# A change to a kernel

A Trainium2 kernel in Tile for eight cores. Each change is traced through the code before it is run; then its result is given, and at the end why.

## The inputs

From the reference program:

~~~python
kernel_name = 'mk_cond_seq_d1_seqx_r2_a3c5b6'
~~~

The reference program's inputs, by name, type and shape, before any split over the cores:

~~~text
x: bfloat16 [2, 2048, 576]
cond_1152: bfloat16 [2, 576]
L0_cond_w_mod: bfloat16 [576, 3456]
L0_cond_b_mod: bfloat16 [3456]
L0_cond_w_qkv: bfloat16 [576, 1728]
L0_cond_b_qkv: bfloat16 [1728]
L0_cond_g_q: bfloat16 [36]
L0_cond_g_k: bfloat16 [36]
L0_cond_w_proj: bfloat16 [576, 576]
L0_cond_b_proj: bfloat16 [576]
L0_cond_w1: bfloat16 [576, 2304]
L0_cond_b1: bfloat16 [2304]
L0_cond_w2: bfloat16 [2304, 576]
L0_cond_b2: bfloat16 [576]
~~~

## The kernel

This version passes the check below.

~~~python
import concourse.bass as bass
import concourse.tile as tile
from concourse import mybir
from concourse.kernels.custom_comms import mesh
from concourse.masks import make_identity
BF = mybir.dt.bfloat16
F32 = mybir.dt.float32
AF = mybir.ActivationFunctionType
ALU = mybir.AluOpType
AX = mybir.AxisListType
GROUP = [list(range(8))]
EPS = 1e-6
H = 576
NT = 16
NS = 9
def input_shard_spec():
    return {}
def kernel(tc, ins, outs):
    nc = tc.nc
    x = ins["x"]
    cond = ins["cond_1152"]
    w_mod, b_mod = ins["L0_cond_w_mod"], ins["L0_cond_b_mod"]
    w_qkv, b_qkv = ins["L0_cond_w_qkv"], ins["L0_cond_b_qkv"]
    g_q, g_k = ins["L0_cond_g_q"], ins["L0_cond_g_k"]
    w_proj, b_proj = ins["L0_cond_w_proj"], ins["L0_cond_b_proj"]
    w1, b1 = ins["L0_cond_w1"], ins["L0_cond_b1"]
    w2, b2 = ins["L0_cond_w2"], ins["L0_cond_b2"]
    out = outs[0]
    pid = nc.sync.partition_id()
    bq = pid // 4
    hg = pid & 3
    from collections import deque
    from contextlib import ExitStack
    es = ExitStack()
    cst = es.enter_context(tc.sbuf_pool(name="cst", bufs=1))
    wk = es.enter_context(tc.sbuf_pool(name="wk", bufs=2))
    pp1 = es.enter_context(tc.sbuf_pool(name="pp1", bufs=1))
    ov = es.enter_context(tc.sbuf_pool(name="ov", bufs=1))
    dr = es.enter_context(tc.tile_pool(name="dr", bufs=2, space=bass.MemoryType.DRAM))
    epool = es.enter_context(tc.sbuf_pool(name="ep", bufs=19))
    ps_s = es.enter_context(tc.psum_pool(name="ps_s", bufs=2))
    ps_av = es.enter_context(tc.psum_pool(name="ps_av", bufs=1))
    ps_bg = es.enter_context(tc.psum_pool(name="ps_bg", bufs=2))
    es.enter_context(tc.manual_schedule(engines={mybir.EngineType.PE, mybir.EngineType.Activation, mybir.EngineType.DVE}))
    def bg_f32(cols=512):
        return ps_bg.tile([128, cols], F32, name="bg")
    def bg_bf():
        return ps_bg.tile([128, 1024], BF, name="bg")
    nc.scalar.preload_act_table_set("natural_log_exp_and_others")
    c3 = cst.tile([3, H], BF, name="c3")
    nc.sync.dma_start(out=c3[0:2, :], in_=cond[:, :])
    nc.sync.dma_start(out=c3[2:3, :], in_=cond[bass.ds(bq, 1), :])
    wma = ov.tile([128, 5, 2 * H], BF, name="wma", offset=0)
    bmrow = cst.tile([1, 6 * H], BF, name="bmrow")
    nc.scalar.dma_start(out=wma[:, 0:4, :], in_=w_mod[0:512, 0 : 2 * H].rearrange("(k p) c -> p k c", p=128))
    nc.scalar.dma_start(out=wma[0:64, 4, :], in_=w_mod[512:576, 0 : 2 * H])
    nc.gpsimd.dma_start(out=bmrow[:, :], in_=b_mod[:].unsqueeze(0))
    xt = ov.tile([128, NT, H], BF, name="xt", offset=20736)
    xT = ov.tile([128, 5, 2048], BF, name="xT", offset=43776)
    def load_x(t0, t1):
        nc.sync.dma_start(
            out=xt[:, t0:t1, :],
            in_=x[bass.ds(bq, 1), t0 * 128 : t1 * 128, :].rearrange("o (t p) f -> p (o t) f", p=128),
        )
    def load_xT(a, b):
        for k in range(5):
            f0 = k * 128 if k < 4 else H - 128
            nc.sync.dma_start_transpose(
                out=xT[:, k, a:b], in_=x[bass.ds(bq, 1), a:b, f0 : f0 + 128].rearrange("o t f -> (o t) f")
            )
    wraw = ov.tile([128, 5, 432], BF, name="wraw", offset=11520)
    brow = cst.tile([1, 432], BF, name="brow")
    for part in range(3):
        cs = slice(part * 144, part * 144 + 144)
        src = bass.ds(hg * 144 + part * H, 144)
        nc.sync.dma_start(out=wraw[:, 0:4, cs], in_=w_qkv[0:512, src].rearrange("(k p) c -> p k c", p=128))
        nc.sync.dma_start(out=wraw[64:128, 4, cs], in_=w_qkv[512:576, src])
    load_x(0, 4)
    load_xT(0, 1024)
    nc.sync.dma_start(
        out=brow[:, :].rearrange("o (t c) -> o t c", t=3),
        in_=b_qkv[:].rearrange("(o t c) -> o t c", o=1, t=3)[:, :, bass.ds(hg * 144, 144)],
    )
    load_x(4, 8)
    load_xT(1024, 2048)
    load_x(8, 16)
    nc.gpsimd.memset(wraw[0:64, 4, :], 0.0)
    gg = cst.tile([128, 2], BF, name="gg")
    nc.gpsimd.memset(gg[:], 1.0)
    ident = cst.tile([128, 128], BF, name="ident")
    make_identity(nc, ident[:])
    ones = cst.tile([128, 128], BF, name="ones")
    nc.gpsimd.memset(ones[:], 1.0)
    mhalf = cst.tile([128, 16], F32, name="mhalf")
    nc.gpsimd.memset(mhalf[:], -0.5)
    vaug = cst.tile([128, NT, 4, 37], BF, name="vaug")
    nc.gpsimd.memset(vaug[:, :, :, 36:37], 1.0)
    qns = []
    for i in range(4):
        q = cst.tile([128, 2, 8, 64], BF, name=f"qn{i}")
        nc.gpsimd.memset(q[:], 0.0)
        nc.gpsimd.memset(q[:, :, 4:8, 36:37], 1.0)
        qns.append(q)
    for half in range(2):
        nc.gpsimd.dma_start(out=gg[half * 64 : half * 64 + 36, 0:1], in_=g_q[:].unsqueeze(1))
        nc.gpsimd.dma_start(out=gg[half * 64 : half * 64 + 36, 1:2], in_=g_k[:].unsqueeze(1))
    epsv = cst.tile([128, 1], F32, name="epsv")
    nc.gpsimd.memset(epsv[:], EPS)
    eps36 = cst.tile([128, 1], F32, name="eps36")
    nc.gpsimd.memset(eps36[:], 36.0 * EPS)
    gvec = cst.tile([128, 1], F32, name="gvec")
    nc.gpsimd.memset(gvec[:], 1.0)
    def rsqrt(t, src, eps):
        nc.scalar.activation(t, src, AF.Ln, bias=eps[:])
        nc.scalar.activation(t, t, AF.Exp, scale=-0.5)
    for half in range(2):
        sl = slice(half * 64, half * 64 + 36)
        nc.gpsimd.tensor_tensor(out=gvec[sl], in0=gg[sl, 0:1], in1=gg[sl, 1:2], op=ALU.mult)
        nc.gpsimd.tensor_scalar(out=gvec[sl], in0=gvec[sl], scalar1=6.0, scalar2=None, op0=ALU.mult)
    KP = [128, 128, 128, 128, 64]
    pc = bg_bf()
    for k in range(5):
        nc.tensor.transpose(pc[0 : KP[k], k * 4 : k * 4 + 3], c3[0:3, k * 128 : k * 128 + KP[k]], ident[0:3, 0:3])
    cT = cst.tile([128, 5, 4], F32, name="cT")
    eT = cst.tile([128, 5, 4], F32, name="eT")
    siluT = cst.tile([128, 5, 4], BF, name="siluT")
    siluM = cst.tile([128, 5, 128], BF, name="siluM")
    nc.vector.memset(cT[:], 0.0)
    nc.vector.tensor_copy(cT[:, 0:4, 0:3], pc[:, 0:16].rearrange("p (k j) -> p k j", j=4)[:, :, 0:3])
    nc.vector.tensor_copy(cT[0:64, 4, 0:3], pc[0:64, 16:19])
    nc.scalar.activation(eT[:], cT[:], AF.Exp, scale=-1.0)
    nc.vector.tensor_scalar(out=eT[:], in0=eT[:], scalar1=1.0, scalar2=None, op0=ALU.add)
    nc.vector.reciprocal(out=eT[:], in_=eT[:])
    nc.vector.tensor_tensor(out=siluT[:], in0=cT[:], in1=eT[:], op=ALU.mult)
    wc = cst.tile([128, 5, 432], BF, name="wc")
    wmean = cst.tile([128, 5, 8], F32, name="wmean")
    nc.vector.tensor_reduce(
        out=wmean[:], in_=wraw[:, :, 0:288].rearrange("p s (h d) -> p s h d", d=36), axis=AX.X, op=ALU.add
    )
    nc.vector.tensor_scalar(out=wmean[:], in0=wmean[:], scalar1=-1.0 / 36.0, scalar2=None, op0=ALU.mult)
    for s in range(5):
        nc.gpsimd.tensor_tensor(
            out=wc[:, s, 0:288].rearrange("p (h d) -> p h d", d=36),
            in0=wraw[:, s, 0:288].rearrange("p (h d) -> p h d", d=36),
            in1=wmean[:, s, :].unsqueeze(2).to_broadcast([128, 8, 36]),
            op=ALU.add,
        )
    nc.vector.tensor_copy(wc[:, :, 288:432], wraw[:, :, 288:432])
    rst = cst.tile([128, NT], F32, name="rst")
    smv = cst.tile([128, NT, 2], F32, name="smv")
    def stats(t0, t1):
        for t in range(t0, t1):
            st = wk.tile([128, 2, 6], F32, name="st")
            for hf in range(2):
                nc.vector.bn_stats(out=st[:, hf, :], in_=xt[:, t, hf * 288 : hf * 288 + 288])
            nc.vector.bn_aggr(out=smv[:, t, :], in_=st[:, :, :])
    def stats_r(t0, t1):
        rsqrt(rst[:, t0:t1], smv[:, t0:t1, 1], epsv)
    pm = bg_f32()
    def mod_col(v):
        for s in range(5):
            f0 = s * 128 if s < 4 else H - 128
            j = v * 5 + s
            ws = slice(v * H + f0, v * H + f0 + 128)
            for k in range(6):
                nc.tensor.matmul(
                    pm[:, j : j + 1],
                    lhsT=wma[0 : KP[k], k, ws] if k < 5 else bmrow[0:1, ws],
                    rhs=siluT[0 : KP[k], k, 2:3] if k < 5 else ones[0:1, 0:1],
                    start=(k == 0),
                    stop=(k == 5),
                    skip_group_check=True,
                )
    mod_col(1)
    mod_col(0)
    sc1 = cst.tile([128, 5], F32, name="sc1")
    shb = cst.tile([128, 5], F32, name="shb")
    ssM = cst.tile([128, 2, 5, 128], BF, name="ssM")
    stats(0, 4)
    stats_r(0, 4)
    nc.vector.tensor_scalar(out=sc1[:], in0=pm[:, 5:10], scalar1=1.0, scalar2=None, op0=ALU.add)
    nc.vector.tensor_copy(ssM[:, 0, :, :], sc1[:].unsqueeze(2).to_broadcast([128, 5, 128]))
    nc.vector.tensor_copy(shb[:], pm[:, 0:5])
    pcs = bg_f32()
    for s in range(5):
        nc.tensor.matmul(pcs[:, 0:432], lhsT=ssM[:, 0, s, :], rhs=wc[:, s, :], start=(s == 0), stop=(s == 4))
    ncs = cst.tile([128, 432], F32, name="ncs")
    nc.vector.tensor_copy(ssM[:, 1, :, :], shb[:].unsqueeze(2).to_broadcast([128, 5, 128]))
    nc.vector.tensor_scalar(out=ncs[:], in0=pcs[:, 0:432], scalar1=-1.0 / H, scalar2=None, op0=ALU.mult)
    pb = bg_f32()
    for s in range(5):
        nc.tensor.matmul(pb[:, 0:432], lhsT=ssM[:, 1, s, :], rhs=wc[:, s, :], start=(s == 0), stop=False)
    nc.tensor.matmul(pb[:, 0:432], lhsT=ones[0:1, :], rhs=brow[0:1, :], start=False, stop=True)
    wq = cst.tile([128, 5, 432], BF, name="wq")
    nc.gpsimd.memset(wq[0:64, 4, :], 0.0)
    for s in range(4):
        nc.vector.scalar_tensor_tensor(
            out=wq[:, s, :], in0=wc[:, s, :], scalar=sc1[:, s : s + 1], in1=ncs[:], op0=ALU.mult, op1=ALU.add
        )
    wsc = cst.tile([128, 432], F32, name="wsc")
    hi = slice(64, 128)
    nc.gpsimd.tensor_scalar(out=wsc[hi], in0=wc[hi, 4, :], scalar1=sc1[hi, 4:5], scalar2=None, op0=ALU.mult)
    nc.gpsimd.tensor_tensor(out=wq[hi, 4, :], in0=wsc[hi], in1=ncs[hi], op=ALU.add)
    bias = cst.tile([128, 432], F32, name="bias")
    bmean = cst.tile([128, 8], F32, name="bmean")
    nc.vector.tensor_copy(bias[:], pb[:, 0:432])
    nc.vector.tensor_reduce(
        out=bmean[:], in_=bias[:, 0:288].rearrange("p (h d) -> p h d", d=36), axis=AX.X, op=ALU.add
    )
    nc.vector.tensor_scalar(out=bmean[:], in0=bmean[:], scalar1=-1.0 / 36.0, scalar2=None, op0=ALU.mult)
    nc.vector.tensor_tensor(
        out=bias[:, 0:288].rearrange("p (h d) -> p h d", d=36),
        in0=bias[:, 0:288].rearrange("p (h d) -> p h d", d=36),
        in1=bmean[:].unsqueeze(2).to_broadcast([128, 8, 36]),
        op=ALU.add,
    )
    for b in range(2):
        nc.gpsimd.tensor_copy(
            siluM[:, :, b * 64 : b * 64 + 64], siluT[:, :, b : b + 1].to_broadcast([128, 5, 64])
        )
    qT = cst.tile([128, 2, 2048], BF, name="qT")
    kT = cst.tile([128, 2, 2048], BF, name="kT")
    qks, sss = {}, {}
    def qkv_a(m):
        qk = wk.tile([128, 2, 288], BF, name="qk", bufs=4)
        for u in range(2):
            t = 2 * m + u
            pq = bg_f32()
            for s in range(5):
                nc.tensor.matmul(
                    pq[:, 0:432],
                    lhsT=xT[:, s, t * 128 : t * 128 + 128],
                    rhs=wq[:, s, :],
                    start=(s == 0),
                    stop=(s == 4),
                )
            nc.vector.scalar_tensor_tensor(
                out=qk[:, u, :],
                in0=pq[:, 0:288],
                scalar=rst[:, t : t + 1],
                in1=bias[:, 0:288],
                op0=ALU.mult,
                op1=ALU.add,
            )
            nc.scalar.activation(
                vaug[:, t, :, 0:36],
                pq[:, 288:432].rearrange("p (h d) -> p h d", d=36),
                AF.Copy,
                scale=rst[:, t : t + 1],
            )
        sq = wk.tile([128, 2, 288], BF, name="sq")
        nc.gpsimd.tensor_tensor(out=sq[:], in0=qk[:], in1=qk[:], op=ALU.mult)
        qks[m] = (qk, sq)
    def qkv_b(m):
        qk, sq = qks[m]
        ss = wk.tile([128, 16], F32, name="ss")
        nc.vector.tensor_reduce(
            out=ss[:], in_=sq[:].rearrange("p u (h d) -> p (u h) d", d=36), axis=AX.X, op=ALU.add
        )
        rsqrt(ss[:], ss[:], eps36)
        sss[m] = ss
    def qkv_c(m):
        qk, sq = qks[m]
        nc.vector.tensor_tensor(
            out=qns[m % 4][:].rearrange("p u h e -> p (u h) e")[:, :, 0:36],
            in0=qk[:].rearrange("p u (h d) -> p (u h) d", d=36),
            in1=sss[m][:].unsqueeze(2).to_broadcast([128, 16, 36]),
            op=ALU.mult,
        )
    def qkt(m):
        qn = qns[m % 4]
        pt = bg_bf()
        for u in range(2):
            for g in range(4):
                nc.tensor.transpose(
                    pt[:, (g * 2 + u) * 128 : (g * 2 + u) * 128 + 128],
                    qn[:, u, 2 * g : 2 * g + 2, :].rearrange("p h e -> p (h e)"),
                    ident[:],
                )
        tok = slice(m * 256, m * 256 + 256)
        nc.vector.tensor_scalar(
            out=qT[:, :, tok],
            in0=pt[:, 0:512].rearrange("p (g t) -> p g t", g=2),
            scalar1=gvec[:],
            scalar2=None,
            op0=ALU.mult,
        )
        nc.scalar.activation(kT[:, :, tok], pt[:, 512:1024].rearrange("p (g t) -> p g t", g=2), AF.Copy)
    w1s = ov.tile([128, 10, 9 * 128], BF, name="w1s", offset=20736)
    w2s = ov.tile([128, 18, H], BF, name="w2s", offset=0)
    wps = cst.tile([72, 8, H], BF, name="wps")
    gm = {}
    def late_loads():
        nc.sync.dma_start(out=wps[:], in_=w_proj[:, :].rearrange("(k p) c -> p k c", p=72))
        nc.gpsimd.memset(w1s[:, 9, :], 0.0)
        for half in range(2):
            sl = slice(half * 64, half * 64 + 64)
            cs = slice(half * 1152, half * 1152 + 1152)
            nc.sync.dma_start(out=w1s[sl, 0:9, :], in_=w1[:, cs].rearrange("(s p) c -> p s c", p=64))
            nc.sync.dma_start(out=w1s[half * 64 : half * 64 + 1, 9, :], in_=b1[cs].unsqueeze(0))
        nc.sync.dma_start(out=w2s[:], in_=w2[:, :].rearrange("(k p) c -> p k c", p=128))
    wmb = {}
    def load_mod(v):
        wmb[v] = ov.tile([128, 5, H], BF, name=f"wmb{v}", offset=(v % 2) * 5760)
        nc.sync.dma_start(
            out=wmb[v][:, 0:4, :], in_=w_mod[0:512, v * H : v * H + H].rearrange("(k p) c -> p k c", p=128)
        )
        nc.sync.dma_start(out=wmb[v][0:64, 4, :], in_=w_mod[512:576, v * H : v * H + H])
    def mod_vec(v, n):
        if n == 0:
            gm[v] = cst.tile([128, H], F32, name=f"gm{v}")
        t = gm[v]
        p = bg_f32()
        ns = slice(n * 288, n * 288 + 288)
        for k in range(6):
            nc.tensor.matmul(
                p[:, 0:288],
                lhsT=siluM[0 : KP[k], k, :] if k < 5 else ones[0:1, :],
                rhs=wmb[v][0 : KP[k], k, ns] if k < 5 else bmrow[0:1, v * H + n * 288 : v * H + n * 288 + 288],
                start=(k == 0),
                stop=(k == 5),
            )
        nc.vector.tensor_scalar(
            out=t[:, ns], in0=p[:, 0:288], scalar1=1.0 if v == 4 else 0.0, scalar2=None, op0=ALU.add
        )
    gbp = cst.tile([128, H], F32, name="gbp")
    gb2 = cst.tile([128, H], F32, name="gb2")
    xr = {}
    def bias_vec(bvec, v, dst):
        bb = pp1.tile([128, H], BF, name="bb")
        nc.sync.dma_start(out=bb[:], in_=bvec[:].unsqueeze(0).to_broadcast([128, H]))
        nc.gpsimd.tensor_tensor(out=dst[:], in0=bb[:], in1=gm[v][:], op=ALU.mult)
    def emit_s(c, pair, kt):
        S = ps_s.tile([128, 2, 512], F32, name="S")
        for h in range(2):
            sl = slice(h * 64, h * 64 + 64)
            nc.tensor.matmul(
                S[:, h, :],
                lhsT=kT[sl, pair, kt * 128 : kt * 128 + 128],
                rhs=qT[sl, pair, c * 512 : c * 512 + 512],
                start=True,
                stop=True,
            )
        E = epool.tile([128, 2, 512], BF, name="E")
        nc.scalar.activation(E[:], S[:], AF.Exp)
        return E
    acc = {}
    def emit_av(c, pair, kt, E):
        if kt == 0:
            acc["a"] = ps_av.tile([128, 8, 37], F32, name="accA")
            acc["b"] = ps_av.tile([128, 8, 37], F32, name="accB")
        for h in range(2):
            for j in range(4):
                for half, key in ((0, "a"), (1, "b")):
                    sl = slice(half * 64, half * 64 + 64)
                    nc.tensor.matmul(
                        acc[key][:, h * 4 + j, :],
                        lhsT=E[sl, h, j * 128 : j * 128 + 128],
                        rhs=vaug[sl, kt, 2 * pair + h, :],
                        start=(kt == 0 and h == 0 and j == 0),
                        stop=(kt == NT - 1),
                        skip_group_check=True,
                    )
    O = {}
    def finish_unit(c, pair):
        if pair == 0:
            O[c] = wk.tile([128, 4, 4, 36], BF, name="O")
        t = wk.tile([128, 8, 37], F32, name="ot")
        r = wk.tile([128, 8], F32, name="orr")
        nc.vector.tensor_copy(t[:], acc["a"][:])
        nc.vector.tensor_tensor(out=t[:], in0=t[:], in1=acc["b"][:], op=ALU.add)
        nc.vector.reciprocal(out=r[:], in_=t[:, :, 36])
        nc.vector.tensor_tensor(
            out=t[:, :, 0:36], in0=t[:, :, 0:36], in1=r[:].unsqueeze(2).to_broadcast([128, 8, 36]), op=ALU.mult
        )
        nc.vector.tensor_tensor(
            out=O[c][:, :, 2 * pair : 2 * pair + 2, :].rearrange("p j h d -> p h j d"),
            in0=t[:, :, 0:36].rearrange("p (h j) d -> p h j d", h=2),
            in1=bias[:, 288 + pair * 72 : 288 + pair * 72 + 72]
            .rearrange("p (h d) -> p h d", h=2)
            .unsqueeze(2)
            .to_broadcast([128, 2, 4, 36]),
            op=ALU.add,
        )
    def exchange(c):
        rc = wk.tile([128, 4, 2, 72], BF, name="rc")
        if c < 2:
            nc.gpsimd.tensor_copy(rc[:, 0, 0, 0:20].rearrange("p (k t) -> p k t", k=5), xT[:, :, 511::512])
        mesh.tile_mesh_alltoall_device(
            tc,
            rc[:].rearrange("p j g d -> p (j g d)"),
            O[c][:].rearrange("p j h d -> p (j h d)"),
            "R (S a) f -> S (R a) f",
            replica_groups=GROUP,
        )
        return rc
    def load_res(c):
        xo = wk.tile([128, H], BF, name="xo")
        for b in range(2):
            nc.sync.dma_start(
                out=xo[b * 64 : b * 64 + 64, :],
                in_=x[b, c * 512 : (c + 1) * 512, :]
                .rearrange("(j s a) f -> s j a f", j=4, s=8)[bass.ds(pid, 1)]
                .rearrange("s j a f -> (s j) a f"),
            )
        r = wk.tile([128, H], F32, name="xr")
        nc.gpsimd.tensor_tensor(out=r[:], in0=xo[:], in1=gbp[:], op=ALU.add)
        xr[c] = r
    def post(c, rc):
        for _ in range(5):
            yield
        pt = bg_bf()
        for j in range(4):
            for g in range(2):
                nc.tensor.transpose(pt[0:72, (g * 4 + j) * 128 : (g * 4 + j) * 128 + 128], rc[:, j, g, :], ident[:])
        oT = pp1.tile([72, 2, 4, 2, 4, 16], BF, name="oT")
        for g in range(2):
            nc.vector.tensor_copy(
                oT[:, g, :, :, :, :].rearrange("p h b j a -> p j b h a"),
                pt[0:72, g * 512 : g * 512 + 512].rearrange("p (j b h a) -> p j b h a", j=4, b=2, h=4),
            )
        yield
        yield
        y = ov.tile([128, H], F32, name="y", offset=43776)
        pps = [bg_f32(), bg_f32()]
        for n in range(2):
            pp = pps[n]
            ns = slice(n * 288, n * 288 + 288)
            for i in range(8):
                nc.tensor.matmul(
                    pp[:, 0:288],
                    lhsT=oT[:, i % 2, i // 2, :, :, :].rearrange("p b j a -> p (b j a)"),
                    rhs=wps[:, i, ns],
                    start=(i == 0),
                    stop=(i == 7),
                )
                if i == 3:
                    yield
            nc.vector.tensor_tensor(out=y[:, ns], in0=pp[:, 0:288], in1=gm[2][:, ns], op=ALU.mult)
            yield
        nc.vector.tensor_tensor(out=y[:], in0=y[:], in1=xr[c][:], op=ALU.add)
        st = wk.tile([128, 2, 6], F32, name="st2")
        mv = wk.tile([128, 2], F32, name="mv2")
        rs = wk.tile([128, 1], F32, name="rs2")
        for hf in range(2):
            nc.vector.bn_stats(out=st[:, hf, :], in_=y[:, hf * 288 : hf * 288 + 288])
        nc.vector.bn_aggr(out=mv[:], in_=st[:])
        nc.gpsimd.tensor_scalar(out=rs[:], in0=mv[:, 1:2], scalar1=EPS, scalar2=None, op0=ALU.add)
        nc.gpsimd.tensor_tensor(out=rs[:], in0=rs[:], in1=mhalf[:, 0:1], op=ALU.pow)
        xm = ov.tile([128, H], F32, name="xm", offset=46080)
        xn = pp1.tile([128, H], BF, name="xn")
        nc.vector.scalar_tensor_tensor(
            out=xm[:], in0=y[:], scalar=mv[:, 0:1], in1=gm[4][:], op0=ALU.subtract, op1=ALU.mult
        )
        nc.vector.scalar_tensor_tensor(
            out=xn[:], in0=xm[:], scalar=rs[:], in1=gm[3][:], op0=ALU.mult, op1=ALU.add
        )
        yb = ov.tile([128, H], F32, name="yb", offset=48384)
        nc.gpsimd.tensor_tensor(out=yb[:], in0=y[:], in1=gb2[:], op=ALU.add)
        for _ in range(5):
            yield
        x2 = pp1.tile([128, NS, 128], BF, name="x2T")
        for lo, hi in ((0, 5), (5, 9)):
            px = bg_bf()
            for s in range(lo, hi):
                for u in range(2):
                    nc.tensor.transpose(
                        px[u * 64 : u * 64 + 64, (s - lo) * 128 : (s - lo) * 128 + 128],
                        xn[:, s * 64 : s * 64 + 64],
                        ident[:],
                    )
            nc.vector.tensor_copy(x2[:, lo:hi, :].rearrange("p s t -> p (s t)"), px[:, 0 : (hi - lo) * 128])
            yield
        yield
        hT = ov.tile([128, 2, 9, 128], BF, name="hT", offset=52992)
        hu = ov.tile([128, 2, 9, 128], BF, name="hu", offset=57600)
        ph = [bg_f32(), bg_f32()]
        def gelu_pre(f0, f1):
            h = hT[:, :, f0:f1, :]
            w = hu[:, :, f0:f1, :]
            nc.vector.tensor_tensor(out=w, in0=h, in1=h, op=ALU.mult)
            nc.vector.tensor_scalar(
                out=w, in0=w, scalar1=0.7978845608 * 0.044715, scalar2=0.7978845608, op0=ALU.mult, op1=ALU.add
            )
            nc.vector.tensor_tensor(out=w, in0=w, in1=h, op=ALU.mult)
        def gelu_act(f0, f1):
            w = hu[:, :, f0:f1, :]
            nc.scalar.activation(w, w, AF.Tanh)
        def gelu_post(f0, f1):
            h = hT[:, :, f0:f1, :]
            w = hu[:, :, f0:f1, :]
            nc.vector.tensor_scalar(out=w, in0=w, scalar1=0.5, scalar2=0.5, op0=ALU.mult, op1=ALU.add)
            nc.vector.tensor_tensor(out=h, in0=h, in1=w, op=ALU.mult)
        for f in range(9):
            q = f % 4
            for s in range(10):
                for u in range(2):
                    sl = slice(u * 64, u * 64 + 64)
                    nc.tensor.matmul(
                        ph[u][:, q * 128 : q * 128 + 128],
                        lhsT=w1s[sl, s, f * 128 : f * 128 + 128],
                        rhs=x2[sl, s, :] if s < 9 else ones[sl, :],
                        start=(s == 0),
                        stop=(s == 9),
                        skip_group_check=True,
                    )
            if f % 2 == 1 or f == 8:
                f0 = f - 1 if f < 8 else 8
                for u in range(2):
                    nc.vector.tensor_copy(
                        hT[:, u, f0 : f + 1, :].rearrange("p f t -> p (f t)"),
                        ph[u][:, (f0 % 4) * 128 : q * 128 + 128],
                    )
            yield
            if f == 4:
                gelu_pre(0, 4)
            if f == 6:
                gelu_act(0, 4)
            if f == 8:
                gelu_pre(4, 9)
                gelu_post(0, 4)
        z = ov.tile([128, H], F32, name="z", offset=50688)
        zo = pp1.tile([128, H], BF, name="zo")
        order = [u * 9 + f for f in range(9) for u in range(2)]
        for n in range(2):
            ns = slice(n * 288, n * 288 + 288)
            pz = [bg_f32(), bg_f32()]
            for i, f in enumerate(order):
                if n == 0 and i == 8:
                    yield
                    gelu_act(4, 9)
                    yield
                    yield
                    gelu_post(4, 9)
                    yield
                for u in range(2):
                    sl = slice(u * 64, u * 64 + 64)
                    nc.tensor.matmul(
                        pz[u][:, 0:288],
                        lhsT=hT[sl, f // 9, f % 9, :],
                        rhs=w2s[sl, f, ns],
                        start=(i == 0),
                        stop=(i == 17),
                    )
                if i % 4 == 3 or i == 17:
                    yield
            nc.vector.tensor_copy(z[:, ns], pz[0][:, 0:288])
            nc.vector.tensor_tensor(out=z[:, ns], in0=z[:, ns], in1=pz[1][:, 0:288], op=ALU.add)
            nc.gpsimd.tensor_tensor(out=z[:, ns], in0=z[:, ns], in1=gm[5][:, ns], op=ALU.mult)
            nc.gpsimd.tensor_tensor(out=zo[:, ns], in0=z[:, ns], in1=yb[:, ns], op=ALU.add)
        every = dr.tile([8, 128 * H], BF, name="every")
        mesh.tile_mesh_allgather_device(
            tc,
            every[:].rearrange("r (p f) -> (r p) f", f=H),
            zo[:],
            "R p f -> S (R p) f",
            replica_groups=GROUP,
        )
        for b in range(2):
            nc.sync.dma_start(
                out=out[b, c * 512 : (c + 1) * 512, :].rearrange("(j s a) f -> s j (a f)", j=4, s=8),
                in_=every[:, b * 64 * H : (b + 1) * 64 * H].rearrange("s (j e) -> s j e", j=4),
            )
    LAG = 2
    bgq = deque()
    avq = deque()
    held = []
    state = {"n": 0}
    def run_bg():
        while bgq:
            try:
                next(bgq[0])
                return
            except StopIteration:
                bgq.popleft()
    def drain_av(age, limit):
        k = 0
        while avq and k < limit and state["n"] - avq[0][0] >= age:
            _, c, pair, kt, E = avq.popleft()
            emit_av(c, pair, kt, E)
            k += 1
            if kt == NT - 1:
                finish_unit(c, pair)
                if pair == 1:
                    bgq.append(post(c, exchange(c)))
                    break
    def step(c, pair, kt, hold=False):
        E = emit_s(c, pair, kt)
        (held if hold else avq).append((state["n"], c, pair, kt, E))
        drain_av(LAG, 2)
        run_bg()
        state["n"] += 1
    qkv_a(0)
    qkv_a(1)
    qkv_b(0)
    stats(4, 8)
    stats_r(4, 8)
    qkv_c(0)
    qkv_a(2)
    qkv_b(1)
    qkt(0)
    qkv_c(1)
    qkv_a(3)
    qkv_b(2)
    qkt(1)
    stats(8, 16)
    stats_r(8, 16)
    def prep():
        load_mod(2)
        load_mod(3)
        yield
        yield
        mod_vec(2, 0)
        yield
        mod_vec(2, 1)
        load_mod(4)
        yield
        mod_vec(3, 0)
        yield
        mod_vec(3, 1)
        load_mod(5)
        bias_vec(b_proj, 2, gbp)
        yield
        yield
        mod_vec(4, 0)
        yield
        mod_vec(4, 1)
        late_loads()
        yield
        mod_vec(5, 0)
        yield
        mod_vec(5, 1)
        bias_vec(b2, 5, gb2)
        load_res(0)
        yield
    bgq.append(prep())
    for m in range(1, 8):
        kts = range(4) if m == 1 else (2 * m, 2 * m + 1)
        jobs = deque()
        if m + 1 < 8:
            jobs.append(lambda: qkv_c(m + 1))
        if m + 3 < 8:
            jobs.append(lambda: qkv_a(m + 3))
        if m + 1 < 8:
            jobs.append(lambda: qkt(m + 1))
        if m + 2 < 8:
            jobs.append(lambda: qkv_b(m + 2))
        for kt in kts:
            for pair in range(2):
                if jobs:
                    jobs.popleft()()
                step(0, pair, kt, hold=(pair == 1))
        while jobs:
            jobs.popleft()()
    avq.extend(held)
    for c in range(1, 4):
        load_res(c)
        for pair in range(2):
            for kt in range(NT):
                step(c, pair, kt)
    while avq:
        drain_av(0, 100)
    while bgq:
        run_bg()
    es.close()
~~~

## The check

Each version is built for the chip and then run in the instruction-level simulator with its race detector on. The run must end, and the outputs must be finite and agree with the reference within bounds. A version can fail by a data race, a semaphore race, a deadlock, NaN or inf, wrong values, a read of memory that it has not written, or a refusal by the build. The simulator fills memory that was never written with NaN and refuses most reads of bytes that still belong to an earlier tile. Tile gives a tile its slot at its first write; tiles of one tag take their slots in the order in which the code first writes them, while other ready work may be reordered; a deadlock over slots is found when the kernel is built.

## Change 1, to the kernel above

~~~diff
--- before.py
+++ after.py
@@ -37,11 +37,11 @@
     pp1 = es.enter_context(tc.sbuf_pool(name="pp1", bufs=1))
     ov = es.enter_context(tc.sbuf_pool(name="ov", bufs=1))
     dr = es.enter_context(tc.tile_pool(name="dr", bufs=2, space=bass.MemoryType.DRAM))
-    epool = es.enter_context(tc.sbuf_pool(name="ep", bufs=19))
+    epool = es.enter_context(tc.sbuf_pool(name="ep", bufs=18))
     ps_s = es.enter_context(tc.psum_pool(name="ps_s", bufs=2))
     ps_av = es.enter_context(tc.psum_pool(name="ps_av", bufs=1))
     ps_bg = es.enter_context(tc.psum_pool(name="ps_bg", bufs=2))
-    es.enter_context(tc.manual_schedule(engines={mybir.EngineType.PE, mybir.EngineType.Activation, mybir.EngineType.DVE}))
+    es.enter_context(tc.manual_schedule(engines={mybir.EngineType.PE, mybir.EngineType.Activation, mybir.EngineType.DVE, mybir.EngineType.Pool}))
     def bg_f32(cols=512):
         return ps_bg.tile([128, cols], F32, name="bg")
     def bg_bf():
@@ -52,9 +52,12 @@
     nc.sync.dma_start(out=c3[2:3, :], in_=cond[bass.ds(bq, 1), :])
     wma = ov.tile([128, 5, 2 * H], BF, name="wma", offset=0)
     bmrow = cst.tile([1, 6 * H], BF, name="bmrow")
-    nc.scalar.dma_start(out=wma[:, 0:4, :], in_=w_mod[0:512, 0 : 2 * H].rearrange("(k p) c -> p k c", p=128))
-    nc.scalar.dma_start(out=wma[0:64, 4, :], in_=w_mod[512:576, 0 : 2 * H])
     nc.gpsimd.dma_start(out=bmrow[:, :], in_=b_mod[:].unsqueeze(0))
+    def load_wma(eng, v):
+        vs = slice(v * H, v * H + H)
+        eng.dma_start(out=wma[:, 0:4, vs], in_=w_mod[0:512, vs].rearrange("(k p) c -> p k c", p=128))
+        eng.dma_start(out=wma[0:64, 4, vs], in_=w_mod[512:576, vs])
+    load_wma(nc.scalar, 1)
     xt = ov.tile([128, NT, H], BF, name="xt", offset=20736)
     xT = ov.tile([128, 5, 2048], BF, name="xT", offset=43776)
     def load_x(t0, t1):
@@ -75,6 +78,7 @@
         src = bass.ds(hg * 144 + part * H, 144)
         nc.sync.dma_start(out=wraw[:, 0:4, cs], in_=w_qkv[0:512, src].rearrange("(k p) c -> p k c", p=128))
         nc.sync.dma_start(out=wraw[64:128, 4, cs], in_=w_qkv[512:576, src])
+    load_wma(nc.sync, 0)
     load_x(0, 4)
     load_xT(0, 1024)
     nc.sync.dma_start(
@@ -93,14 +97,9 @@
     nc.gpsimd.memset(ones[:], 1.0)
     mhalf = cst.tile([128, 16], F32, name="mhalf")
     nc.gpsimd.memset(mhalf[:], -0.5)
-    vaug = cst.tile([128, NT, 4, 37], BF, name="vaug")
-    nc.gpsimd.memset(vaug[:, :, :, 36:37], 1.0)
+    vaug = cst.tile([128, NT, 4, 48], BF, name="vaug")
+    nc.gpsimd.memset(vaug[:, :, :, 36:48], 1.0)
     qns = []
-    for i in range(4):
-        q = cst.tile([128, 2, 8, 64], BF, name=f"qn{i}")
-        nc.gpsimd.memset(q[:], 0.0)
-        nc.gpsimd.memset(q[:, :, 4:8, 36:37], 1.0)
-        qns.append(q)
     for half in range(2):
         nc.gpsimd.dma_start(out=gg[half * 64 : half * 64 + 36, 0:1], in_=g_q[:].unsqueeze(1))
         nc.gpsimd.dma_start(out=gg[half * 64 : half * 64 + 36, 1:2], in_=g_k[:].unsqueeze(1))
@@ -110,13 +109,14 @@
     nc.gpsimd.memset(eps36[:], 36.0 * EPS)
     gvec = cst.tile([128, 1], F32, name="gvec")
     nc.gpsimd.memset(gvec[:], 1.0)
+    for i in range(4):
+        q = cst.tile([128, 2, 8, 64], BF, name=f"qn{i}")
+        nc.gpsimd.memset(q[:], 0.0)
+        nc.gpsimd.memset(q[:, :, 4:8, 36:37], 1.0)
+        qns.append(q)
     def rsqrt(t, src, eps):
         nc.scalar.activation(t, src, AF.Ln, bias=eps[:])
         nc.scalar.activation(t, t, AF.Exp, scale=-0.5)
-    for half in range(2):
-        sl = slice(half * 64, half * 64 + 36)
-        nc.gpsimd.tensor_tensor(out=gvec[sl], in0=gg[sl, 0:1], in1=gg[sl, 1:2], op=ALU.mult)
-        nc.gpsimd.tensor_scalar(out=gvec[sl], in0=gvec[sl], scalar1=6.0, scalar2=None, op0=ALU.mult)
     KP = [128, 128, 128, 128, 64]
     pc = bg_bf()
     for k in range(5):
@@ -139,13 +139,17 @@
     )
     nc.vector.tensor_scalar(out=wmean[:], in0=wmean[:], scalar1=-1.0 / 36.0, scalar2=None, op0=ALU.mult)
     for s in range(5):
-        nc.gpsimd.tensor_tensor(
+        (nc.vector if s < 3 else nc.gpsimd).tensor_tensor(
             out=wc[:, s, 0:288].rearrange("p (h d) -> p h d", d=36),
             in0=wraw[:, s, 0:288].rearrange("p (h d) -> p h d", d=36),
             in1=wmean[:, s, :].unsqueeze(2).to_broadcast([128, 8, 36]),
             op=ALU.add,
         )
-    nc.vector.tensor_copy(wc[:, :, 288:432], wraw[:, :, 288:432])
+    nc.scalar.activation(wc[:, :, 288:432], wraw[:, :, 288:432], AF.Copy)
+    for half in range(2):
+        sl = slice(half * 64, half * 64 + 36)
+        nc.gpsimd.tensor_tensor(out=gvec[sl], in0=gg[sl, 0:1], in1=gg[sl, 1:2], op=ALU.mult)
+        nc.gpsimd.tensor_scalar(out=gvec[sl], in0=gvec[sl], scalar1=6.0, scalar2=None, op0=ALU.mult)
     rst = cst.tile([128, NT], F32, name="rst")
     smv = cst.tile([128, NT, 2], F32, name="smv")
     def stats(t0, t1):
@@ -172,35 +176,36 @@
                     skip_group_check=True,
                 )
     mod_col(1)
-    mod_col(0)
     sc1 = cst.tile([128, 5], F32, name="sc1")
     shb = cst.tile([128, 5], F32, name="shb")
     ssM = cst.tile([128, 2, 5, 128], BF, name="ssM")
-    stats(0, 4)
-    stats_r(0, 4)
     nc.vector.tensor_scalar(out=sc1[:], in0=pm[:, 5:10], scalar1=1.0, scalar2=None, op0=ALU.add)
     nc.vector.tensor_copy(ssM[:, 0, :, :], sc1[:].unsqueeze(2).to_broadcast([128, 5, 128]))
-    nc.vector.tensor_copy(shb[:], pm[:, 0:5])
     pcs = bg_f32()
     for s in range(5):
         nc.tensor.matmul(pcs[:, 0:432], lhsT=ssM[:, 0, s, :], rhs=wc[:, s, :], start=(s == 0), stop=(s == 4))
+    mod_col(0)
+    stats(0, 2)
     ncs = cst.tile([128, 432], F32, name="ncs")
+    nc.vector.tensor_scalar(out=ncs[:], in0=pcs[:, 0:432], scalar1=-1.0 / H, scalar2=None, op0=ALU.mult)
+    wq = cst.tile([128, 5, 432], BF, name="wq")
+    nc.gpsimd.memset(wq[0:64, 4, :], 0.0)
+    wsc = cst.tile([128, 432], F32, name="wsc")
+    nc.gpsimd.tensor_scalar(out=wsc[:], in0=wc[:, 3, :], scalar1=sc1[:, 3:4], scalar2=None, op0=ALU.mult)
+    nc.gpsimd.tensor_tensor(out=wq[:, 3, :], in0=wsc[:], in1=ncs[:], op=ALU.add)
+    for s in (0, 1, 2, 4):
+        sl = slice(0, 128) if s < 4 else slice(64, 128)
+        nc.vector.scalar_tensor_tensor(
+            out=wq[sl, s, :], in0=wc[sl, s, :], scalar=sc1[sl, s : s + 1], in1=ncs[sl], op0=ALU.mult, op1=ALU.add
+        )
+    nc.vector.tensor_copy(shb[:], pm[:, 0:5])
     nc.vector.tensor_copy(ssM[:, 1, :, :], shb[:].unsqueeze(2).to_broadcast([128, 5, 128]))
-    nc.vector.tensor_scalar(out=ncs[:], in0=pcs[:, 0:432], scalar1=-1.0 / H, scalar2=None, op0=ALU.mult)
     pb = bg_f32()
     for s in range(5):
         nc.tensor.matmul(pb[:, 0:432], lhsT=ssM[:, 1, s, :], rhs=wc[:, s, :], start=(s == 0), stop=False)
     nc.tensor.matmul(pb[:, 0:432], lhsT=ones[0:1, :], rhs=brow[0:1, :], start=False, stop=True)
-    wq = cst.tile([128, 5, 432], BF, name="wq")
-    nc.gpsimd.memset(wq[0:64, 4, :], 0.0)
-    for s in range(4):
-        nc.vector.scalar_tensor_tensor(
-            out=wq[:, s, :], in0=wc[:, s, :], scalar=sc1[:, s : s + 1], in1=ncs[:], op0=ALU.mult, op1=ALU.add
-        )
-    wsc = cst.tile([128, 432], F32, name="wsc")
-    hi = slice(64, 128)
-    nc.gpsimd.tensor_scalar(out=wsc[hi], in0=wc[hi, 4, :], scalar1=sc1[hi, 4:5], scalar2=None, op0=ALU.mult)
-    nc.gpsimd.tensor_tensor(out=wq[hi, 4, :], in0=wsc[hi], in1=ncs[hi], op=ALU.add)
+    stats(2, 4)
+    stats_r(0, 4)
     bias = cst.tile([128, 432], F32, name="bias")
     bmean = cst.tile([128, 8], F32, name="bmean")
     nc.vector.tensor_copy(bias[:], pb[:, 0:432])
@@ -223,16 +228,17 @@
     qks, sss = {}, {}
     def qkv_a(m):
         qk = wk.tile([128, 2, 288], BF, name="qk", bufs=4)
+        early = ps_s.tile([128, 2, 512], F32, name="S") if m < 4 else None
         for u in range(2):
             t = 2 * m + u
-            pq = bg_f32()
-            for s in range(5):
+            pq = early[:, u, :] if m < 4 else bg_f32()[:]
+            for i, s in enumerate((0, 1, 2, 4, 3)):
                 nc.tensor.matmul(
                     pq[:, 0:432],
                     lhsT=xT[:, s, t * 128 : t * 128 + 128],
                     rhs=wq[:, s, :],
-                    start=(s == 0),
-                    stop=(s == 4),
+                    start=(i == 0),
+                    stop=(i == 4),
                 )
             nc.vector.scalar_tensor_tensor(
                 out=qk[:, u, :],
@@ -347,8 +353,8 @@
     acc = {}
     def emit_av(c, pair, kt, E):
         if kt == 0:
-            acc["a"] = ps_av.tile([128, 8, 37], F32, name="accA")
-            acc["b"] = ps_av.tile([128, 8, 37], F32, name="accB")
+            acc["a"] = ps_av.tile([128, 8, 48], F32, name="accA")
+            acc["b"] = ps_av.tile([128, 8, 48], F32, name="accB")
         for h in range(2):
             for j in range(4):
                 for half, key in ((0, "a"), (1, "b")):
@@ -367,8 +373,8 @@
             O[c] = wk.tile([128, 4, 4, 36], BF, name="O")
         t = wk.tile([128, 8, 37], F32, name="ot")
         r = wk.tile([128, 8], F32, name="orr")
-        nc.vector.tensor_copy(t[:], acc["a"][:])
-        nc.vector.tensor_tensor(out=t[:], in0=t[:], in1=acc["b"][:], op=ALU.add)
+        nc.vector.tensor_copy(t[:], acc["a"][:, :, 0:37])
+        nc.vector.tensor_tensor(out=t[:], in0=t[:], in1=acc["b"][:, :, 0:37], op=ALU.add)
         nc.vector.reciprocal(out=r[:], in_=t[:, :, 36])
         nc.vector.tensor_tensor(
             out=t[:, :, 0:36], in0=t[:, :, 0:36], in1=r[:].unsqueeze(2).to_broadcast([128, 8, 36]), op=ALU.mult
@@ -384,7 +390,7 @@
         )
     def exchange(c):
         rc = wk.tile([128, 4, 2, 72], BF, name="rc")
-        if c < 2:
+        if c == 0:
             nc.gpsimd.tensor_copy(rc[:, 0, 0, 0:20].rearrange("p (k t) -> p k t", k=5), xT[:, :, 511::512])
         mesh.tile_mesh_alltoall_device(
             tc,
@@ -406,9 +412,11 @@
         r = wk.tile([128, H], F32, name="xr")
         nc.gpsimd.tensor_tensor(out=r[:], in0=xo[:], in1=gbp[:], op=ALU.add)
         xr[c] = r
-    def post(c, rc):
-        for _ in range(5):
-            yield
+    saved = {}
+    def post(c, rc, back):
+        z0, z1 = (back(0), back(1)) if back else (None, None)
+        yield from z0 if z0 else range(5)
+        yield
         pt = bg_bf()
         for j in range(4):
             for g in range(2):
@@ -422,9 +430,8 @@
         yield
         yield
         y = ov.tile([128, H], F32, name="y", offset=43776)
-        pps = [bg_f32(), bg_f32()]
         for n in range(2):
-            pp = pps[n]
+            pp = bg_f32()
             ns = slice(n * 288, n * 288 + 288)
             for i in range(8):
                 nc.tensor.matmul(
@@ -452,13 +459,17 @@
         nc.vector.scalar_tensor_tensor(
             out=xm[:], in0=y[:], scalar=mv[:, 0:1], in1=gm[4][:], op0=ALU.subtract, op1=ALU.mult
         )
+        if z1:
+            next(z1)
+            yield
+            next(z1)
+            yield
         nc.vector.scalar_tensor_tensor(
             out=xn[:], in0=xm[:], scalar=rs[:], in1=gm[3][:], op0=ALU.mult, op1=ALU.add
         )
+        yield from z1 if z1 else range(3)
         yb = ov.tile([128, H], F32, name="yb", offset=48384)
         nc.gpsimd.tensor_tensor(out=yb[:], in0=y[:], in1=gb2[:], op=ALU.add)
-        for _ in range(5):
-            yield
         x2 = pp1.tile([128, NS, 128], BF, name="x2T")
         for lo, hi in ((0, 5), (5, 9)):
             px = bg_bf()
@@ -471,10 +482,10 @@
                     )
             nc.vector.tensor_copy(x2[:, lo:hi, :].rearrange("p s t -> p (s t)"), px[:, 0 : (hi - lo) * 128])
             yield
-        yield
         hT = ov.tile([128, 2, 9, 128], BF, name="hT", offset=52992)
         hu = ov.tile([128, 2, 9, 128], BF, name="hu", offset=57600)
         ph = [bg_f32(), bg_f32()]
+        saved[c] = (hT, yb)
         def gelu_pre(f0, f1):
             h = hT[:, :, f0:f1, :]
             w = hu[:, :, f0:f1, :]
@@ -491,6 +502,7 @@
             w = hu[:, :, f0:f1, :]
             nc.vector.tensor_scalar(out=w, in0=w, scalar1=0.5, scalar2=0.5, op0=ALU.mult, op1=ALU.add)
             nc.vector.tensor_tensor(out=h, in0=h, in1=w, op=ALU.mult)
+        k = 0
         for f in range(9):
             q = f % 4
             for s in range(10):
@@ -504,6 +516,9 @@
                         stop=(s == 9),
                         skip_group_check=True,
                     )
+                k += 1
+                if k % 7 == 0:
+                    yield
             if f % 2 == 1 or f == 8:
                 f0 = f - 1 if f < 8 else 8
                 for u in range(2):
@@ -511,28 +526,27 @@
                         hT[:, u, f0 : f + 1, :].rearrange("p f t -> p (f t)"),
                         ph[u][:, (f0 % 4) * 128 : q * 128 + 128],
                     )
-            yield
-            if f == 4:
+            if f == 3:
                 gelu_pre(0, 4)
-            if f == 6:
+            if f == 5:
                 gelu_act(0, 4)
-            if f == 8:
-                gelu_pre(4, 9)
+            if f == 7:
                 gelu_post(0, 4)
+        gelu_pre(4, 9)
+        yield
+        yield
+        gelu_act(4, 9)
+        yield
+        gelu_post(4, 9)
+    def back(c):
+        hT, yb = saved[c]
         z = ov.tile([128, H], F32, name="z", offset=50688)
         zo = pp1.tile([128, H], BF, name="zo")
         order = [u * 9 + f for f in range(9) for u in range(2)]
-        for n in range(2):
+        def half(n):
             ns = slice(n * 288, n * 288 + 288)
             pz = [bg_f32(), bg_f32()]
             for i, f in enumerate(order):
-                if n == 0 and i == 8:
-                    yield
-                    gelu_act(4, 9)
-                    yield
-                    yield
-                    gelu_post(4, 9)
-                    yield
                 for u in range(2):
                     sl = slice(u * 64, u * 64 + 64)
                     nc.tensor.matmul(
@@ -542,25 +556,32 @@
                         start=(i == 0),
                         stop=(i == 17),
                     )
-                if i % 4 == 3 or i == 17:
+                if i % 4 == 3:
                     yield
             nc.vector.tensor_copy(z[:, ns], pz[0][:, 0:288])
             nc.vector.tensor_tensor(out=z[:, ns], in0=z[:, ns], in1=pz[1][:, 0:288], op=ALU.add)
             nc.gpsimd.tensor_tensor(out=z[:, ns], in0=z[:, ns], in1=gm[5][:, ns], op=ALU.mult)
             nc.gpsimd.tensor_tensor(out=zo[:, ns], in0=z[:, ns], in1=yb[:, ns], op=ALU.add)
-        every = dr.tile([8, 128 * H], BF, name="every")
-        mesh.tile_mesh_allgather_device(
-            tc,
-            every[:].rearrange("r (p f) -> (r p) f", f=H),
-            zo[:],
-            "R p f -> S (R p) f",
-            replica_groups=GROUP,
-        )
-        for b in range(2):
-            nc.sync.dma_start(
-                out=out[b, c * 512 : (c + 1) * 512, :].rearrange("(j s a) f -> s j (a f)", j=4, s=8),
-                in_=every[:, b * 64 * H : (b + 1) * 64 * H].rearrange("s (j e) -> s j e", j=4),
-            )
+            yield
+            if n == 1:
+                every = dr.tile([8, 128 * H], BF, name="every")
+                mesh.tile_mesh_allgather_device(
+                    tc,
+                    every[:].rearrange("r (p f) -> (r p) f", f=H),
+                    zo[:],
+                    "R p f -> S (R p) f",
+                    replica_groups=GROUP,
+                )
+                for b in range(2):
+                    nc.sync.dma_start(
+                        out=out[b, c * 512 : (c + 1) * 512, :].rearrange("(j s a) f -> s j (a f)", j=4, s=8),
+                        in_=every[:, b * 64 * H : (b + 1) * 64 * H].rearrange("s (j e) -> s j e", j=4),
+                    )
+        return half
+    def last(c):
+        half = back(c)
+        yield from half(0)
+        yield from half(1)
     LAG = 2
     bgq = deque()
     avq = deque()
@@ -582,8 +603,13 @@
             if kt == NT - 1:
                 finish_unit(c, pair)
                 if pair == 1:
-                    bgq.append(post(c, exchange(c)))
+                    rc = exchange(c)
+                    bgq.append(post_after(c, rc))
+                    if c == 3:
+                        bgq.append(last(3))
                     break
+    def post_after(c, rc):
+        yield from post(c, rc, back(c - 1) if c else None)
     def step(c, pair, kt, hold=False):
         E = emit_s(c, pair, kt)
         (held if hold else avq).append((state["n"], c, pair, kt, E))
@@ -592,8 +618,9 @@
         state["n"] += 1
     qkv_a(0)
     qkv_a(1)
+    stats(4, 6)
     qkv_b(0)
-    stats(4, 8)
+    stats(6, 8)
     stats_r(4, 8)
     qkv_c(0)
     qkv_a(2)
@@ -603,8 +630,6 @@
     qkv_a(3)
     qkv_b(2)
     qkt(1)
-    stats(8, 16)
-    stats_r(8, 16)
     def prep():
         load_mod(2)
         load_mod(3)
@@ -639,12 +664,18 @@
         jobs = deque()
         if m + 1 < 8:
             jobs.append(lambda: qkv_c(m + 1))
+        if m == 1:
+            jobs.append(lambda: stats(8, 10))
+            jobs.append(lambda: (stats(10, 12), stats_r(8, 12)))
         if m + 3 < 8:
             jobs.append(lambda: qkv_a(m + 3))
         if m + 1 < 8:
             jobs.append(lambda: qkt(m + 1))
         if m + 2 < 8:
             jobs.append(lambda: qkv_b(m + 2))
+        if m == 1:
+            jobs.append(lambda: stats(12, 14))
+            jobs.append(lambda: (stats(14, 16), stats_r(12, 16)))
         for kt in kts:
             for pair in range(2):
                 if jobs:
~~~

### Trace

1. The hunks, in order:
 - `ep` goes from 19 to 18 slots of 2048 bytes, and Pool joins `manual_schedule`.
 - `wma` is loaded by column half: half 1 on the scalar queue, half 0 on sync.
 - `vaug` widens from 37 to 48, and its ones fill 36:48.
 - The `qns` memsets and the `gvec` products move later.
 - `wc` is split between DVE (s<3) and Pool (s=3,4), and its V columns go to ACT.
 - `mod_col(0)`, `stats`, `ncs`, `wq`, `shb`, `pb` are reordered. `wq[:,3]` goes to Pool and `wq[64:128,4]` to DVE.
 - `qkv_a` uses an `S` tile for m<4 and contracts in order 0,1,2,4,3.
 - `accA/accB` widen to 48 and are read 0:37.
 - The `xT` copy into `rc` stays only for c==0.
 - `post` loses its second half to `back`, run inside the next `post`; `last(3)` ends the work. The yields change.
 - `stats(8,16)` becomes jobs of m=1.

2. Space. `vaug` was 16·4·37·2 = 4736 bytes and is now 16·4·48·2 = 6144, which is +1408. `ep` gives back 2048. The net is −640 bytes. An accumulator is 8·48·4 = 1536 bytes, inside a 2 KiB bank. PSUM is 2·2 banks for `S`, 2 for `acc`, 2 for `bg`: eight. Space closes.

3. Are 18 `E` slots enough? During c=0 odd steps go to `held`, even steps to `avq`, and entry n drains at n+2. At n=31, 15 are held, entry 30 waits, and the new one makes 17. After `avq.extend(held)` there are entry 30 plus 16 held, 17 in all. Step 32 calls `emit_s` before `drain_av`, giving 18 live: exactly the pool. That step then drains entry 30 and held kt 0, leaving 16. Step 33 peaks at 17. The ACT write at n=32 therefore needs no slot that a later AV matmul would free. No cycle arises, though there is no slack.

4. Does the prologue write everything it reads? `load_wma(nc.scalar, 1)` fills columns 576:1152, which `mod_col(1)` reads; half 0 is filled under the same tile for `mod_col(0)`. Row block 4 is read only to `KP[4]`=64, as loaded. `wc[:,s,0:288]` is written for all five s, and `wc[:,:,288:432]` by ACT. `wraw[0:64,4,:]` is zeroed and 64:128 loaded. `wq` gets s=0,1,2 and the upper half of 4 from DVE, s=3 from Pool, and the lower half of 4 from the memset. `sl` is applied to `out`, `in0`, `scalar` and `in1` alike, so all operands start at partition 64 together. Nothing is unwritten.

5. Does `mod_col(0)` disturb `pm[:,5:10]`? Its `start` clears written-bits over the bank, and the Trainium skill's PSUM page says bits are cleared, not data. Columns 5:10 are complete sums by then. `sc1` reads them before `mod_col(0)` is emitted in any case. For `bg` slots: `pc` and `pm` take both, `pcs` follows `pc`, and `pb` follows `pcs` after `ncs` has read it. Each release precedes the next first write in code order.

6. The early `S` tiles: `early[:, u, :]` is one bank per u, 432 columns of fp32 within 512. Four `qkv_a` calls (m=0..3) all precede the first `step`, and the loop calls start at m+3=4, so no `S` tile is left open when `emit_s` begins. DVE and ACT both read one bank; Tile orders same-bank accesses of two engines. The contraction has `start=(i==0)` and `stop=(i==4)`. This closes.

7. The accumulators: `rhs=vaug[sl, kt, 2*pair+h, :]` is 48 wide and matches `acc[key][:, h*4+j, :]`. The one `start` per bank is at h=0, j=0, kt=0; the other groups use disjoint columns with cleared bits and overwrite. Columns 36:48 are ones, so finite. `t[:, :, 36]` still holds the denominator.

8. Moved statistics against the overlay of `xt` by `w1s` (both at offset 20736). Could `late_loads` be emitted before the last `stats`? For m=1 there are eight jobs: `qkv_c(2)`, stats 8–10, stats 10–12 with `stats_r(8,12)`, `qkv_a(4)`, `qkt(2)`, `qkv_b(3)`, stats 12–14, stats 14–16. They are popped before steps 0 to 7. In `prep`, `late_loads` lies in the ninth call, at step n=8. So the Pool memset of `w1s` follows every `xt` read, by one step. `qkv_a(4)` reads `rst` 8 and 9 after `stats_r(8,12)`; `qkv_a(6)` at m=3 reads 12 and 13, ready since m=1.

9. Pool in code order: can a Pool write wait on a slot freed only by later code? The old copy for c=1 read `xT` after `y` (offset 43776, over `xT`) had been written in code order; on an ordered Pool that would be a cycle. `if c == 0` removes it. Held kt 15 drains at n=40, so `exchange(0)` and its copy are emitted at n=40, while `y` of post(0) is first written at n=49. Closed.

10. `xr` has two slots, and `load_res(2)` at n=64 needs `xr[0]` released. post(0) spends six calls (n=40–45), then 46, 47, four for projection (48–51), and reads `xr[0]` at n=52. post(0) ends in its 33rd call, n=72, and post(1) starts there. It reads `xr[1]` at n=84, before `load_res(3)` at n=96. `rc` and `O`, also two slots, are reused at n=97 (`rc(2)`), long after post(0)'s reads. No cycle.

11. Deferred `back(c-1)`: `saved[c-1]` is set before post(c-1) ends, and `bgq` runs generators one after another, so `post_after` evaluates `back(c-1)` late enough. `half` yields at i=3,7,11,15 and once after its DVE/Pool work: five. In `post`, z0 finishes before `pt`. z1 is advanced twice, then `yield from z1` gives three more and runs the allgather. Only after that come `yb` and `hT` of the new c, so the old `yb` and `hT` are not overwritten. `z` (50688–52992) overlaps neither `y` nor `xm`. The two `pz` tiles are alone in `bg` while z0 or z1 runs: `pp` was read before. `gelu_post(4,9)` ends post before half(0) reads `hT`. For c=3, `last(3)` is queued after post(3), so all four chunks are written to `out`.

12. The GELU loop: `ph` columns are reused at f=4 and f=8 after the copies at f=1 and f=7. `gelu_pre(0,4)` at f=3 follows the copy of f=2,3; `gelu_act` at 5 and `gelu_post` at 7 keep order. The 90 inner trips yield 12 times. Data order is unchanged.

13. Removed `rc` copy for c=1: did it keep remote writes from overlapping the crossbar transposes of `xT`? The Trainium skill's page on hangs warns against that overlap. For c=0 the copy still waits on `xT`. For c=1 the exchange is emitted at n=65, with its send of `O[1]` depending on attention over all `xT` columns. The mesh helper's ready-signal code is left out, so its engine is not shown; no printed line shows a conflict.

14. Weighing: no fault was met. The riskiest new accesses are the 18-slot `E` pool, closed by the count at n=32 in step 3, and the ordered Pool memset of `w1s`, closed by the eight jobs before the ninth `prep` call. What stays open is the unseen mesh code under an ordered Pool. The forecast is a pass.

Verdict before the run: it passes the check (chance of passing: 82 in 100).

### Result

The version passed the check.

## Why change 1 passed

A near version deadlocked:

~~~text
concourse.bass_interp.DeadlockException: Deadlock detected!
Tile y_1825 (needed by I-1864, InstTensorTensor from kernel.py::446) is waiting for a slot of tag 'offset=43776 bytes=2304 bufs=1 align_bytes=32' of pool 'ov' (bufs=1); live tiles on the bytes of that tag's free slots: xT_134.
If tiles on the same bytes must be live at the same time, give one of them other bytes, for example with offset= or a larger ring window.
Core 0, ins I-1918, InstTensorTensor from kernel.py::446 deadlocked waiting for instruction I-1864, InstTensorTensor from kernel.py::446 to start in instruction I-1918
[cut]
~~~

From that version to this one:

~~~diff
--- before.py
+++ after.py
@@ -391,5 +391,5 @@
     def exchange(c):
         rc = wk.tile([128, 4, 2, 72], BF, name="rc")
-        if c < 2:
+        if c == 0:
             nc.gpsimd.tensor_copy(rc[:, 0, 0, 0:20].rearrange("p (k t) -> p k t", k=5), xT[:, :, 511::512])
         mesh.tile_mesh_alltoall_device(
~~~

The easiest break was the bytes `xT` shares with `y`: `y` has `offset=43776`, the start of `xT`, so `y` can be first written only after the last read of `xT`. Two reads matter: `qkv_a`, which ends before chunk 1, and the copy of `xT[:, :, 511::512]` in `exchange`.

With `if c == 0` that copy is emitted at n=40, and `y` of post(0) is first written at n=49. Every `xT` reader then stands ahead of `y` in code order.

With `if c < 2` a second copy is emitted at n=65. Pool is now in `manual_schedule`, so this copy stays behind post(0)'s Pool work, such as `rs`, whose `mv` comes from `y`. `y` waits for `xT`, `xT` for the copy, and the copy for `y`. The message names the first link, not the copy: `y_1825` waits on `offset=43776`, with `xT_134` live. I-1918 waits on I-1864, likely the second and first `y[:, ns]` products on ordered DVE.

The starting kernel also had `c < 2`. There Pool was not in the manual set, and the copy needs only `xT` and a free `rc` slot, so it could likely be placed ahead of `y` (which placement was chosen is not printed).

The deciding rule, slot at first write and code order on a manual engine, comes from the code, the stated check and the message.

On a chip. No chip run of this version is shown, and a pass in the simulator leaves that open.

The trace in hindsight. The forecast was right, and step 9 decided it: it names the cycle and `if c == 0`. Step 14 nevertheless ranks the `E` pool and `w1s` as riskiest.

Step 10 is false in "`rc` and `O`, also two slots, are reused at n=97": `O[2]` is first written in `finish_unit(2, 0)` at n=81; only `rc(2)` is at 97. `O[0]` is sent from n=40, so its conclusion holds.

Step 12 names the wrong copy in "at f=4 and f=8 after the copies at f=1 and f=7": column block 0 of f=4 is copied at f=5, before f=8.

Step 13 rested on the left-out mesh code. The pass settles the 18 slots of step 3, a question of the build, and that code in the checker only.

To carry over. When an engine joins a manual schedule, list each of its reads of a tile whose bytes a later tile takes over. Check that every such read is emitted before any work on that engine that first writes the later tile or depends on it.
